# A change to a kernel

A Trainium2 kernel in raw Bass. Each change is traced through the code before it is run; then its result is given, and at the end why.

## The kernel

This version passes the check below. Parts that the changes do not touch are left out, as marked.

~~~python
from collections import namedtuple
from contextlib import ExitStack
import numpy as np
import concourse.bass as bass
from concourse import mybir
ALU = mybir.AluOpType
ACT = mybir.ActivationFunctionType
AX = mybir.AxisListType
F32 = mybir.dt.float32
BF16 = mybir.dt.bfloat16
P = 128
SEQS, L, D = 16, 1024, 256
# ... lines 13 to 30 left out
AH, AD = 16, 16
# ... lines 32 to 55 left out
    for here, after in zip(nums, nums[1:] + [None]):
# ... lines 57 to 183 left out
                                     start=(a == 0), stop=(a == HALVES - 1))
                for a in range(HALVES):
                    last = nc.tensor.matmul(ps[0:SLOTS, 4, 0:D], hsT[:, a, :], whhT[:, a, 2 * D:],
                                            start=(a == 0), stop=(a == HALVES - 1))
                last.then_inc(s.pe, 1)
                for c in range(HALVES):
                    for a in range(HALVES):
                        nc.tensor.matmul(ps[:, 5 + c, 0:D], wv[:, a, c * P:(c + 1) * P], woT[:, a, :],
                                         start=(a == 0), stop=(a == HALVES - 1))
                for a in range(HALVES):
                    last = nc.tensor.matmul(ps[0:SLOTS, 7, 0:D], bvb[:, a, :], woT[:, a, :],
                                            start=(a == 0), stop=(a == HALVES - 1))
                last.then_inc(s.pe, 1)
    clear(nc, s)
def norm_statistics(nc, k, s, settle, x, u):
    pair = slice(2 * u, 2 * u + 2)
    for t in (2 * u, 2 * u + 1):
        last = nc.vector.bn_stats(k.stats[:, t, :], x[:, t, :])
    settle(last)
    for t in (2 * u, 2 * u + 1):
        last = nc.vector.bn_aggr(k.mv[:, t, :], k.stats[:, t, :])
    settle(last)
    nc.vector.tensor_scalar(k.vare[:, pair], k.mv[:, pair, 1], EPS, None, ALU.add).then_inc(s.var, 1)
def inverse_deviations(nc, k, s, pool):
    for u in range(T // 2):
        pair = slice(2 * u, 2 * u + 2)
        pool.wait_ge(s.var, u + 1)
        nc.gpsimd.tensor_tensor(k.rstd[:, pair], k.vare[:, pair], k.mhalf[:, 0:2], ALU.pow).then_inc(s.rstd, 1)
def normalise(nc, k, s, dve, x, u):
    dve.wait_ge(s.rstd, u + 1)
    for t in (2 * u, 2 * u + 1):
        nc.vector.tensor_scalar(k.xn[:, t, 0:D], x[:, t, :], k.mv[:, t, 0:1], k.rstd[:, t:t + 1],
                                ALU.subtract, ALU.mult)
def add_and_normalise(nc, k, s, dve, settle, out):
    for u in range(T // 2):
        dve.wait_ge(s.out, u + 1)
        xs = k.x1[:, 2 * u:2 * u + 2, :].rearrange("p t d -> p (t d)")
        settle(nc.vector.tensor_tensor(xs, xs, out(u), ALU.add))
        norm_statistics(nc, k, s, settle, k.x1, u)
        if u:
            normalise(nc, k, s, dve, k.x1, u - 1)
    normalise(nc, k, s, dve, k.x1, T // 2 - 1)
def turn_normed_pe(nc, k, ps, s):
    for n in range(NB):
        for a in range(HALVES):
            for i in range(BANK // P):
                last = nc.tensor.transpose(ps[:, 4 + HALVES * n + a, i * P:(i + 1) * P],
                                           k.xn[:, n * (BANK // P) + i, a * P:(a + 1) * P], k.ident[:])
            last.then_inc(s.xn_turned, 1)
def turn_normed_act(nc, k, ps, s, act):
    for n in range(NB):
        act.wait_ge(s.xn_turned, HALVES * n + 1)
        nc.scalar.activation(k.xnT[:, 0, n * BANK:(n + 1) * BANK], ps[:, 4 + HALVES * n, :], ACT.Copy).then_inc(s.xn0, 1)
def turn_normed_dve(nc, k, ps, s, dve):
    for n in range(NB):
        dve.wait_ge(s.xn_turned, HALVES * n + 2)
        nc.vector.tensor_copy(k.xnT[:, 1, n * BANK:(n + 1) * BANK], ps[:, 4 + HALVES * n + 1, :]).then_inc(s.xn1, 1)
def first_norm(nc, k, s, io):
    with nc.Block() as block:
        @block.scalar
        def _(act):
            act.wait_ge(io.loaded, 16)
            act.wait_ge(io.stored, 16)
            nc.scalar.activation(k.x1[:].rearrange("p t d -> p (t d)"), k.x0[:].rearrange("p t d -> p (t d)"), ACT.Copy)
        @block.vector
        def _(dve):
            settle = chain_of(dve, s.dve)
            dve.wait_ge(io.loaded, 16)
            for u in range(T // 2):
                norm_statistics(nc, k, s, settle, k.x0, u)
                if u:
                    normalise(nc, k, s, dve, k.x0, u - 1)
            normalise(nc, k, s, dve, k.x0, T // 2 - 1)
        @block.gpsimd
        def _(pool):
            inverse_deviations(nc, k, s, pool)
    nc.sync.sem_clear(range(io.loaded.num, io.stored.num + 1))
    clear(nc, s)
def substitution_tensors(m):
    def two_squares(ap):
# ... lines 264 to 270 stand in the diff
        settle(nc.vector.tensor_tensor(product[:, 0:i, 0:i], block_a[:, i:i + 1, 0:i].to_broadcast([P, i, i]),
                                       X[:, 0:i, 0:i].rearrange("p j c -> p c j"), ALU.mult))
        last = nc.vector.tensor_reduce(X[:, i, 0:i], product[:, 0:i, 0:i], AX.X, ALU.add)
        if i < rows[-1]:
            settle(last)
    return last
def project_and_convolve(nc, k, m, rep, pre, A, bounce, ps, s):
    def channel_major(ap):
        return ap.rearrange("p t d -> p (t d)").rearrange("p (a l) -> p a l", a=HALVES)
    vT, acc = channel_major(m.delta_tm), channel_major(m.ev[:])
    sq = [channel_major(m.local_tm), channel_major(m.mid_tm)]
    outs = [m.kT, vT, m.qT]
    AB = 6
    GRAM = (4, 0, 2, 4)
    BETA, SS = slice(0, T * H), (slice(2 * T * H, 3 * T * H), slice(4 * T * H, 5 * T * H))
    with nc.Block() as block:
        @block.gpsimd
        def _(pool):
            nc.gpsimd.memset(pre[:, :, :, 0:3], 0.0).then_inc(s.padded, 1)
            pool.wait_ge(s.padded, 1)
            nc.gpsimd.memset(rep[:, :, 0:PAD + SHIFTS - 1], 0.0).then_inc(s.padded, 1)
            X = substitution_tensors(m)[2]
            pool.wait_ge(s.sums, 1)
            nc.gpsimd.memset(X, 0.0).then_inc(s.unit, 1)
            pool.wait_ge(s.unit, 1)
            nc.gpsimd.memset(X.rearrange("p i j -> p (i j)")[:, 0:CHUNK * CHUNK:CHUNK + 1], 1.0).then_inc(s.unit, 1)
        @block.sync
        def _(sp):
            sp.wait_ge(s.padded, 2)
            sp.wait_ge(s.silu, 2 * HALVES)
            for sh in range(SHIFTS):
                for g in range(P // CG):
                    sp.dma_start(rep[CG * sh:CG * (sh + 1), g::P // CG, PAD + sh:PAD + L],
                                 vT[CG * g:CG * (g + 1), :, 0:L - sh]).then_inc(s.rep, 16)
            sp.wait_ge(s.a, T)
            for b in range(BLOCKS):
                part = slice(CHUNK * b, CHUNK * (b + 1))
                sp.dma_start(bounce[0, b].rearrange("g r c -> r g c"),
                             by_blocks(A, P)[part, :, part]).then_inc(s.blocks_out, 16)
            sp.wait_ge(s.rep, 16 * SHIFTS * (P // CG))
            sp.wait_ge(s.blocks_out, 16 * BLOCKS)
            block_a = substitution_tensors(m)[0]
            sp.wait_ge(s.turned, T)
            sp.dma_start(block_a, bounce[0].rearrange("b g r c -> (b g) r c")).then_inc(s.blocks, 16)
        @block.tensor
        def _(pe):
            def to_token_major(i):
                pe.wait_ge(s.silu, HALVES * (i + 1))
                if i == 0:
                    pe.wait_ge(s.a, 6)
                for u in range(T // 2):
                    if i == 1:
                        pe.wait_ge(s.tm, u + 1)
                    for j in range(2):
                        for a in range(HALVES):
                            last = nc.tensor.transpose(ps[:, u, j * D + a * P:j * D + (a + 1) * P],
                                                       outs[i][:, a, (2 * u + j) * P:(2 * u + j + 1) * P], k.ident[:])
                    last.then_inc(s.turned, 1)
            def sums_of_squares(i):
                for a in range(HALVES):
                    pe.wait_ge(s.squared, HALVES * i + a + 1)
                    for t in range(T):
                        first = SS[i].start + t * H + 2 * a
                        last = nc.tensor.matmul(ps[:, AB, first:first + 2], sq[i][:, a, t * P:(t + 1) * P], k.ones2[:],
                                                start=False, stop=True, skip_group_check=True)
                last.then_inc(s.sums, 1)
            turn_normed_pe(nc, k, ps, s)
            for i, w in enumerate((k.wk, k.wv, k.wq)):
                for a in range(HALVES):
                    for n in range(NB):
                        u = (i * HALVES + a) * NB + n
                        if u < NB:
                            pe.wait_ge(s.xn0, n + 1)
                            pe.wait_ge(s.xn1, n + 1)
                        if u >= 4:
                            pe.wait_ge(s.pre, u - 3)
                        for c in range(HALVES):
                            last = nc.tensor.matmul(ps[:, u % 4, :], w[:, c, a * P:(a + 1) * P],
                                                    k.xnT[:, c, n * BANK:(n + 1) * BANK],
                                                    start=(c == 0), stop=(c == HALVES - 1))
# ... lines 351 to 414 left out
        def _(dve):
# ... lines 416 to 456 left out
            substitute(nc, dve, settle, m, range(1, EARLY_ROWS))
    clear(nc, s)
def long_convolutions(nc, k, m, rep, TT, bounce, ps, s):
# ... lines 460 to 467 left out
    with nc.Block() as block:
# ... lines 469 to 532 left out
        def _(dve):
            settle = chain_of(dve, s.dve)
            substitute(nc, dve, settle, m, range(EARLY_ROWS, CHUNK)).then_inc(s.inverse, 1)
# ... lines 536 to 1062 left out
                for n in range(NB):
                    act.wait_ge(s.h_ps, n + 1)
                    nc.scalar.activation(hT[:, n * BANK:(n + 1) * BANK], ps[:, n, :], ACT.Gelu,
                                         bias=k.hbias[:, 0:1]).then_inc(s.h, 1)
                act.wait_ge(s.shifted, 1)
                nc.scalar.activation(alpha[:].rearrange("p t n -> p (t n)"), alpha[:].rearrange("p t n -> p (t n)"),
                                     ACT.Exp).then_inc(s.exp, 1)
                for n in range(NB):
                    act.wait_ge(s.at_ps, n + 1)
                    nc.scalar.activation(alphaT[:, n * BANK:(n + 1) * BANK], ps[0:SLOTS, 4 + n, :],
                                         ACT.Copy).then_inc(s.alphat, 1)
                act.wait_ge(s.rz_in, 1)
                nc.scalar.activation(rz[:], rz[:], ACT.Tanh, scale=0.5).then_inc(s.rz, 1)
                act.wait_ge(s.n_in, 1)
                nc.scalar.activation(new[:], new[:], ACT.Tanh).then_inc(s.n, 1)
            @block.vector
            def _(dve):
                settle = chain_of(dve, s.dve)
                turn_normed_dve(nc, k, ps, s, dve)
                dve.wait_ge(s.logits, 1)
                settle(nc.vector.tensor_tensor(lg[:], ps[:, 2, :].rearrange("p (t n) -> p t n", t=T),
                                               k.b2[:].unsqueeze(1).to_broadcast([P, T, SLOTS]), ALU.add))
                settle(nc.vector.tensor_scalar(lg[:], lg[:], k.invtau[:, 0:1], None, ALU.mult))
                for t in range(T):
                    last = nc.vector.max(top[:, t, :], lg[:, t, :])
                settle(last)
                nc.vector.tensor_tensor(alpha[:], lg[:], top[:, :, 0:1].to_broadcast([P, T, SLOTS]),
                                        ALU.subtract).then_inc(s.shifted, 1)
                for t in range(T):
                    last = nc.vector.match_replace(left[:, t, :], top[:, t, :], lg[:, t, :], NEG)
                settle(last)
                settle(nc.vector.tensor_tensor(left[:], left[:], lg[:], ALU.not_equal))
                dve.wait_ge(s.exp, 1)
                settle(nc.vector.tensor_tensor(alpha[:], alpha[:], left[:], ALU.mult))
                settle(nc.vector.tensor_reduce(total[:], alpha[:], AX.X, ALU.add))
                settle(nc.vector.reciprocal(total[:], total[:]))
                nc.vector.tensor_tensor(alpha[:], alpha[:], bc(total[:], SLOTS), ALU.mult).then_inc(s.alpha, 1)
                dve.wait_ge(s.gathered, 1)
                settle(nc.vector.tensor_scalar(wsum[:], ps[0:SLOTS, 3, D:D + 1], 1e-8, None, ALU.add))
                settle(nc.vector.reciprocal(wsum[:], wsum[:]))
                nc.vector.tensor_scalar(gi[:], ps[0:SLOTS, 3, 0:D], wsum[:, 0:1], None, ALU.mult).then_inc(s.gi, 1)
                dve.wait_ge(s.git_ps, 1)
                nc.vector.tensor_copy(giT[:].rearrange("p a n -> p (a n)"), ps[:, 6, 0:HALVES * SLOTS]).then_inc(s.git, 1)
                dve.wait_ge(s.gates, 1)
                nc.vector.tensor_tensor(rz[:], ps[0:SLOTS, 0, :], k.grz[:], ALU.add).then_inc(s.rz_in, 1)
                dve.wait_ge(s.rz, 1)
                settle(nc.vector.tensor_scalar(rz[:], rz[:], 0.5, 0.5, ALU.mult, ALU.add))
                settle(nc.vector.tensor_tensor(mem[:], rz[:, 0:D], k.hn[:], ALU.mult))
                settle(nc.vector.tensor_tensor(mem[:], mem[:], k.bihn[:], ALU.add))
                dve.wait_ge(s.gates, 2)
                nc.vector.tensor_tensor(new[:], ps[0:SLOTS, 1, 0:D], mem[:], ALU.add).then_inc(s.n_in, 1)
                dve.wait_ge(s.n, 1)
                settle(nc.vector.tensor_tensor(mem[:], k.hs[:], new[:], ALU.subtract))
                settle(nc.vector.tensor_tensor(mem[:], mem[:], rz[:, D:2 * D], ALU.mult))
                nc.vector.tensor_tensor(mem[:], mem[:], new[:], ALU.add).then_inc(s.mem, 1)
                dve.wait_ge(s.memt_ps, 1)
                nc.vector.tensor_copy(memT[:].rearrange("p a n -> p (a n)"), ps[:, 6, 0:HALVES * SLOTS]).then_inc(s.memt, 1)
                dve.wait_ge(s.values_ps, 1)
                nc.vector.tensor_tensor(values[:], ps[0:SLOTS, 7, 0:D], k.bvo[:], ALU.add).then_inc(s.values, 1)
                if store is None:
                    add_and_normalise(nc, k, s, dve, settle, lambda u: ps[:, u, :])
                else:
                    for u in range(T // 2):
                        dve.wait_ge(s.out, u + 1)
                        xs = k.x1[:, 2 * u:2 * u + 2, :].rearrange("p t d -> p (t d)")
                        nc.vector.tensor_tensor(xs, xs, ps[:, u, :], ALU.add).then_inc(s.x_out, 1)
            if store is None:
                @block.gpsimd
                def _(pool):
                    inverse_deviations(nc, k, s, pool)
            else:
                @block.sync
                def _(sp):
                    sp.dma_start(k.x0[:], load).then_inc(io.loaded, 16)
                    sp.wait_ge(s.x_out, T // 2)
                    sp.dma_start(store, k.x1[:]).then_inc(io.stored, 16)
    clear(nc, s)
GH = 4
AG = AH // GH
NBUF = 3
# ... lines 1143 to 1149 stand in the diff
def softmax_attention(nc, k, ps, s, stacked):
    with ExitStack() as tmp:
        def sb(name, shape, dt=F32):
            return tmp.enter_context(nc.sbuf_tensor(name, shape, dt))
        qs = sb("sa_qs", [P, NBUF, GH, L], BF16)
        ks = sb("sa_ks", [P, NBUF, GH, L], BF16)
        va = sb("sa_va", [P, T, AH, AD + 1])
        nm = sb("sa_nm", [P, 2, T, GH, 2])
        otm = sb("sa_otm", [P, T, D])
        rec = sb("sa_rec", [P, BANK // P, GH])
        osb = sb("sa_o", [P, BANK])
        mr = sb("sa_mr", [GH, BANK])
        mp = sb("sa_mp", [GH, 2, 3, L], BF16)
        with ExitStack() as early:
            parts = [early.enter_context(nc.sbuf_tensor(f"sa_parts{i}", [P, 3, HALVES, L], BF16)) for i in range(2)]
            pt = early.enter_context(nc.sbuf_tensor("sa_pt", [P, 2, GH, BANK], F32))
            rest = pt[:].rearrange("p b j l -> p (b j) l")
            pe_use, dve_use = [0], [0]
            def take(pe):
                if pe_use[0] >= RING:
                    pe.wait_ge(s.ring_free, pe_use[0] - RING + 1)
                pe_use[0] += 1
                return ps[:, (pe_use[0] - 1) % RING, :]
            def give(dve):
                dve_use[0] += 1
                dve.wait_ge(s.ring_ready, dve_use[0])
                return ps[:, (dve_use[0] - 1) % RING, :]
            def max_pe(pe, g, first, n):
                if first == 0:
                    pe.wait_ge(stacked[g], 16 * 2 * NCOMB * 2)
                    if g == 0:
                        pe.wait_ge(s.rest, 2 * HALVES * NB)
                for t, j, c in PIECES[first:first + n]:
                    bank = take(pe)
                    w = min(BANK, (t + 1) * P - c * BANK)
                    diagonal = c == t * P // BANK
                    last = nc.tensor.matmul(bank[:, 0:w], qs[0:NCOMB * AD, g % NBUF, j, t * P:(t + 1) * P],
                                            ks[0:NCOMB * AD, g % NBUF, j, c * BANK:c * BANK + w],
                                            start=True, stop=not diagonal, skip_group_check=True)
                    if diagonal:
                        last = nc.tensor.matmul(bank[:, w - P:w], k.identb[:, 0:P], k.causal[:], start=False,
                                                stop=True, skip_group_check=True)
                    last.then_inc(s.ring_ready, 1)
            def max_dve(dve, g, first, n):
                for t, j, c in PIECES[first:first + n]:
                    bank = give(dve)
                    w = min(BANK, (t + 1) * P - c * BANK)
                    nc.vector.tensor_reduce(nm[:, g % 2, t, j, c:c + 1], bank[:, 0:w], AX.X, ALU.max,
                                            negate=True).then_inc(s.ring_free, 1)
            def turn_max_pe(pe, g):
                pe.wait_ge(s.nm, g + 1)
                for n in range(NB):
                    bank = take(pe)
                    for i in range(BANK // P):
                        last = nc.tensor.transpose(bank[0:GH, i * P:(i + 1) * P],
                                                   nm[:, g % 2, n * (BANK // P) + i, :, 0], k.ident[:])
                    last.then_inc(s.ring_ready, 1)
            def turn_max_dve(dve, settle, g):
                late = nm[:, g % 2, BANK // P:T]
                dve.wait_ge(s.ring_free, dve_use[0])
                nc.vector.tensor_tensor(late[:, :, :, 0], late[:, :, :, 0], late[:, :, :, 1], ALU.min)\
                    .then_inc(s.nm, 1)
                if g >= 2:
                    dve.wait_ge(s.m_rows, 16 * 3 * (g - 1))
                for n in range(NB):
                    bank = give(dve)
                    cols = slice(n * BANK, (n + 1) * BANK)
                    settle(nc.vector.tensor_copy(mp[:, g % 2, 0, cols], bank[0:GH, :]))
                    nc.vector.tensor_tensor(mr[:], bank[0:GH, :], mp[:, g % 2, 0, cols], ALU.subtract)\
                        .then_inc(s.ring_free, 1)
                    dve.wait_ge(s.ring_free, dve_use[0])
# ... lines 1221 to 1236 stand in the diff
                    last = nc.tensor.matmul(ps[:, RING + j, off:BANK], ks[0:QROWS, g % NBUF, j, kt * P:(kt + 1) * P],
                                            qs[0:QROWS, g % NBUF, j, n * BANK + off:(n + 1) * BANK],
                                            start=True, stop=not diagonal, skip_group_check=True)
                    if diagonal:
                        last = nc.tensor.matmul(ps[:, RING + j, off:off + P], k.identb[:, 0:P], k.causalT[:],
                                                start=False, stop=True, skip_group_check=True)
                    last.then_inc(s.scores, 1)
            def sums_pe(pe, g, st):
                n, kt = STEPS[st]
                off = max(0, kt * P - n * BANK)
                if kt == 0 and g * NB + n:
                    pe.wait_ge(s.o_out, g * NB + n)
                pe.wait_ge(s.exp, (g * len(STEPS) + st + 1) * GH)
                for j in range(GH):
                    head = (j % 2) * (AH // 2) + 2 * g + j // 2
                    last = nc.tensor.matmul(ps[2 * AD * j:2 * AD * j + AD + 1, 7, off:BANK], va[:, kt, head, :],
                                            pt[:, st % 2, j, off:BANK], start=(kt == 0),
                                            stop=(kt == (n + 1) * (BANK // P) - 1), skip_group_check=True)
                last.then_inc(s.sums, 1)
            def turn_sums_pe(pe, g, n):
                pe.wait_ge(s.o_out, g * NB + n + 1)
                bank = take(pe)
                for i in range(BANK // P):
                    last = nc.tensor.transpose(bank[:, i * P:(i + 1) * P], osb[:, i * P:(i + 1) * P], k.ident[:])
                last.then_inc(s.ring_ready, 1)
            def sums_dve(dve, g, n):
                dve.wait_ge(s.sums, g * len(STEPS) + (n + 1) * (BANK // P) + n * (BANK // P))
                nc.vector.tensor_copy(osb[:], ps[:, 7, :]).then_inc(s.o_out, 1)
            def turn_sums_dve(dve, settle, g, n):
                bank = give(dve).rearrange("p (i j c) -> p i j c", i=BANK // P, j=GH)
                settle(nc.vector.reciprocal(rec[:], bank[:, :, :, AD]))
                view = otm[:].rearrange("p t (a h d) -> p t a h d", a=HALVES, h=AH // 2)
                for hl in range(2):
                    last = nc.vector.tensor_tensor(view[:, n * (BANK // P):(n + 1) * (BANK // P), :, 2 * g + hl, :],
                                                   bank[:, :, 2 * hl:2 * hl + 2, 0:AD],
                                                   bc(rec[:, :, 2 * hl:2 * hl + 2], AD), ALU.mult)
                last.then_inc(s.ring_free, 1)
            with nc.Block() as block:
                @block.gpsimd
                def _(pool):
                    for u in range(2 * HALVES * NB):
                        i, a, n = u // (HALVES * NB), u // NB % HALVES, u % NB
                        cols = slice(n * BANK, (n + 1) * BANK)
                        pool.wait_ge(s.second, u + 1)
                        nc.gpsimd.tensor_tensor(parts[i][:, 2, a, cols], rest[:, u, :], parts[i][:, 1, a, cols],
                                                ALU.subtract).then_inc(s.third, 1)
                    pool.wait_ge(s.third, 2 * HALVES * NB)
                    nc.gpsimd.memset(va[:, :, :, AD:AD + 1], 1.0).then_inc(s.const, 1)
                    pool.wait_ge(s.const, 1)
                    nc.gpsimd.memset(ks[NCOMB * AD:QROWS], 1.0).then_inc(s.const, 1)
                @block.tensor
                def _(pe):
                    turn_normed_pe(nc, k, ps, s)
                    for u in range(2 * HALVES * NB):
                        i, a, n = u // (HALVES * NB), u // NB % HALVES, u % NB
                        if u < NB:
                            pe.wait_ge(s.xn0, n + 1)
                            pe.wait_ge(s.xn1, n + 1)
                        if u >= 4:
                            pe.wait_ge(s.rest, u - 3)
                        for c in range(HALVES):
                            last = nc.tensor.matmul(ps[:, u % 4, :], k.wqkvT[:, c, i * D + a * P:i * D + (a + 1) * P],
                                                    k.xnT[:, c, n * BANK:(n + 1) * BANK],
                                                    start=(c == 0), stop=(c == HALVES - 1))
                        last.then_inc(s.qk_ps, 1)
                    for t in range(T):
                        for c in range(HALVES):
                            last = nc.tensor.matmul(ps[:, 4 + t // 2, (t % 2) * D:(t % 2 + 1) * D],
                                                    k.xnT[:, c, t * P:(t + 1) * P], k.wqkvT[:, c, 2 * D:3 * D],
                                                    start=(t % 2 == 0 and c == 0), stop=(c == HALVES - 1),
                                                    skip_group_check=True)
                        if t % 2:
                            last.then_inc(s.v_ps, 1)
                    max_pe(pe, 0, 0, len(PIECES))
# ... lines 1311 to 1328 stand in the diff
                    def part(u, which):
                        i, a, n = u // (HALVES * NB), u // NB % HALVES, u % NB
                        return parts[i][:, which, a, n * BANK:(n + 1) * BANK]
                    turn_normed_act(nc, k, ps, s, act)
                    for u in range(2 * HALVES * NB + 1):
                        if u < 2 * HALVES * NB:
                            act.wait_ge(s.qk_ps, u + 1)
                            nc.scalar.activation(part(u, 0), ps[:, u % 4, :], ACT.Copy).then_inc(s.first, 1)
                        if u:
                            act.wait_ge(s.rest, u)
                            nc.scalar.activation(part(u - 1, 1), rest[:, u - 1, :], ACT.Copy).then_inc(s.second, 1)
                    for u in range(T // 2):
                        act.wait_ge(s.v_ps, u + 1)
                        nc.scalar.activation(va[:, 2 * u:2 * u + 2, :, 0:AD],
                                             ps[:, 4 + u, :].rearrange("p (t h d) -> p t h d", t=2, h=AH),
                                             ACT.Copy).then_inc(s.v_out, 1)
                    act.wait_ge(s.third, 2 * HALVES * NB)
                    for g in range(AG):
                        for st, (n, kt) in enumerate(STEPS):
                            off = max(0, kt * P - n * BANK)
                            gs = g * len(STEPS) + st
                            if gs >= 2:
                                act.wait_ge(s.sums, gs - 1)
                            for j in range(GH):
                                act.wait_ge(s.scores, gs * GH + j + 1)
                                nc.scalar.activation(pt[:, st % 2, j, off:BANK], ps[:, RING + j, off:BANK], ACT.Exp,
                                                     scale=RATIO).then_inc(s.exp, 1)
                @block.vector
                def _(dve):
                    settle = chain_of(dve, s.dve)
                    turn_normed_dve(nc, k, ps, s, dve)
                    for u in range(2 * HALVES * NB):
                        i, a, n = u // (HALVES * NB), u // NB % HALVES, u % NB
                        dve.wait_ge(s.first, u + 1)
                        nc.vector.tensor_tensor(rest[:, u, :], ps[:, u % 4, :],
                                                parts[i][:, 0, a, n * BANK:(n + 1) * BANK], ALU.subtract).then_inc(s.rest, 1)
                    max_dve(dve, 0, 0, len(PIECES))
                    turn_max_dve(dve, settle, 0)
                    for g in range(AG):
                        for st in range(len(STEPS)):
                            if g and st == 0:
# ... lines 1370 to 1383 stand in the diff
                def _(sp):
                    def stack(g):
                        if g >= NBUF:
                            sp.wait_ge(s.scores, (g - NBUF + 1) * len(STEPS) * GH)
                        for i, (dst, src, order) in enumerate(((qs, parts[0], Q_PARTS), (ks, parts[1], K_PARTS))):
                            if g == 0:
                                sp.wait_ge(s.third, (i + 1) * HALVES * NB)
                            for c in range(NCOMB):
                                for hl in range(2):
                                    sp.dma_start(dst[AD * c:AD * (c + 1), g % NBUF, 2 * hl:2 * hl + 2, :],
                                                 src[AD * (2 * g + hl):AD * (2 * g + hl + 1), order[c], :, :])\
                                        .then_inc(stacked[g], 16)
                    def rows(g):
                        sp.wait_ge(s.m_parts, NB * (g + 1))
                        for c in range(3):
                            sp.dma_start(qs[NCOMB * AD + c:NCOMB * AD + c + 1, g % NBUF, :, :],
                                         mp[:, g % 2, c, :]).then_inc(s.m_rows, 16)
                    for g in range(NBUF):
                        stack(g)
                    rows(0)
                    rows(1)
                    for g in range(NBUF, AG):
                        stack(g)
                    for g in range(2, AG):
                        rows(g)
        oT = sb("sa_ot", [P, HALVES, L])
        with nc.Block() as block:
            @block.tensor
            def _(pe):
                for n in range(NB):
                    for a in range(HALVES):
                        for i in range(BANK // P):
                            last = nc.tensor.transpose(ps[:, HALVES * n + a, i * P:(i + 1) * P],
                                                       otm[:, n * (BANK // P) + i, a * P:(a + 1) * P], k.ident[:])
                        last.then_inc(s.turned, 1)
                for t in range(T):
                    n = t // (BANK // P)
                    pe.wait_ge(s.ot0, n + 1)
                    pe.wait_ge(s.ot1, n + 1)
                    for a in range(HALVES):
                        last = nc.tensor.matmul(ps[:, 4 + t // 2, (t % 2) * D:(t % 2 + 1) * D], oT[:, a, t * P:(t + 1) * P],
                                                k.woutT[:, a, :], start=(t % 2 == 0 and a == 0), stop=(a == HALVES - 1),
                                                skip_group_check=True)
                    if t % 2:
                        last.then_inc(s.out, 1)
            @block.scalar
            def _(act):
                for n in range(NB):
                    act.wait_ge(s.turned, HALVES * n + 1)
                    nc.scalar.activation(oT[:, 0, n * BANK:(n + 1) * BANK], ps[:, HALVES * n, :], ACT.Copy).then_inc(s.ot0, 1)
            @block.vector
            def _(dve):
                settle = chain_of(dve, s.out_dve)
                for n in range(NB):
                    dve.wait_ge(s.turned, HALVES * n + 2)
                    nc.vector.tensor_copy(oT[:, 1, n * BANK:(n + 1) * BANK], ps[:, HALVES * n + 1, :]).then_inc(s.ot1, 1)
                add_and_normalise(nc, k, s, dve, settle, lambda u: ps[:, 4 + u, :])
            @block.gpsimd
            def _(pool):
                inverse_deviations(nc, k, s, pool)
        nc.sync.sem_clear(range(stacked[0].num, stacked[-1].num + 1))
        clear(nc, s)
COMMON = "dve var rstd xn_turned xn0 xn1"
SEMS = {
    "io": "loaded stored",
    "ln": "",
    "su": "loaded all_in const prepared hs pe back",
    "pc": "padded proj pre conv silu beta tanh turned tm squared sums ss gram a blocks_out blocks unit rep",
    "lc": "conv evac turned tm zeroed rnorm inverse inverse_out inverse_in",
    "dr": "zeroed products square summed d_products d_square d_summed at_ps at5 at6 y5_ps z x_ps x10 t01 t23 y6_ps y6 t_ps t6 kq attn ks r u_ps u s_ps state o o_out",
    "ro": "feats ft_ps ft h1_ps h1 logits shifted exp",
    "mi": "part mixed weighted scale_in scale square sq_free normed turned ot0 ot1 out",
    "ff": "h_ps h logits shifted exp alpha gathered at_ps alphat gi git_ps git gates rz_in rz n_in n mem memt_ps memt "
          "values_ps values out x_out",
    "sa": "const first second third rest qk_ps v_ps v_out ring_ready ring_free nm m_parts m_rows scores exp sums o_out "
          "turned ot0 ot1 out out_dve",
}
def sequence(nc, k, ps, s, stacked, bounce, store, load):
    with ExitStack() as first:
        def sf(name, shape):
            return first.enter_context(nc.sbuf_tensor(name, shape, F32))
# ... lines 1465 to 1488 left out
def build(nc, w, y):
    with ExitStack() as ctx:
# ... lines 1491 to 1515 left out
        stacked = [ctx.enter_context(nc.semaphore(f"sa_stacked{g}")) for g in range(AG)]
# ... lines 1517 to 1578 left out
~~~

## The check

Each version is built for the chip and then run in the instruction-level simulator with its race detector on. The run must end, and the outputs must be finite and agree with the reference within bounds. A version can fail by a data race, a semaphore race, a deadlock, NaN or inf, wrong values, a read of memory that it has not written, or a refusal by the build. The simulator fills memory that was never written with NaN and refuses most reads of bytes that still belong to an earlier tile.

## Change 1, to the kernel above

~~~diff
--- before.py
+++ after.py
@@ -264,7 +264,7 @@
         flat = ap.rearrange("p t d -> p (t d)").rearrange("p (s i j) -> p s i j", i=CHUNK, j=CHUNK)
         return flat[:, 0], flat[:, 1]
     return two_squares(m.delta_tm) + two_squares(m.local_tm)
-EARLY_ROWS = 16
+EARLY_ROWS = 10
 def substitute(nc, dve, settle, m, rows):
     block_a, product, X, _ = substitution_tensors(m)
     for i in rows:
@@ -1143,7 +1143,8 @@
 RING = 3
 STEPS = [(n, kt) for n in range(NB) for kt in range((n + 1) * (BANK // P))]
 PIECES = [(t, j, c) for t in range(T) for j in range(GH) for c in range(-(-(t + 1) * P // BANK))]
-PER_STEP = len(PIECES) // len(STEPS)
+PER_STEP = 6
+TURN_STEP = len(PIECES) // PER_STEP
 Q_PARTS = (0, 0, 1, 0, 2, 1)
 K_PARTS = (0, 1, 0, 2, 0, 1)
 RATIO = float(AD) ** -0.5
@@ -1221,16 +1222,16 @@
                     settle(nc.vector.tensor_copy(mp[:, g % 2, 1, cols], mr[:]))
                     nc.vector.tensor_tensor(mp[:, g % 2, 2, cols], mr[:], mp[:, g % 2, 1, cols], ALU.subtract)\
                         .then_inc(s.m_parts, 1)
-            def scores_pe(pe, g, st):
+            def scores_pe(pe, g, st, heads):
                 n, kt = STEPS[st]
-                if st == 0:
+                if st == 0 and heads[0] == 0:
                     pe.wait_ge(s.m_rows, 16 * 3 * (g + 1))
                     if g == 0:
                         pe.wait_ge(s.const, 2)
                         pe.wait_ge(s.v_out, T // 2)
                 off = max(0, kt * P - n * BANK)
                 unit = (g * len(STEPS) + st) * GH
-                for j in range(GH):
+                for j in heads:
                     if unit:
                         pe.wait_ge(s.exp, unit - GH + j + 1)
                     diagonal = kt * P >= n * BANK
@@ -1311,18 +1312,24 @@
                     turn_max_pe(pe, 0)
                     for g in range(AG):
                         for st in range(len(STEPS)):
-                            scores_pe(pe, g, st)
+                            ahead = g + 1 < AG and st < TURN_STEP
+                            scores_pe(pe, g, st, (0, 1))
+                            if ahead:
+                                max_pe(pe, g + 1, st * PER_STEP, 2)
+                            scores_pe(pe, g, st, (2, 3))
+                            if ahead:
+                                max_pe(pe, g + 1, st * PER_STEP + 2, 2)
                             if st:
                                 sums_pe(pe, g, st - 1)
-                            if g + 1 < AG:
-                                max_pe(pe, g + 1, st * PER_STEP, PER_STEP)
+                            if ahead:
+                                max_pe(pe, g + 1, st * PER_STEP + 4, PER_STEP - 4)
                             if g and st == 1:
                                 turn_sums_pe(pe, g - 1, 1)
                             if st == BANK // P + 1:
                                 turn_sums_pe(pe, g, 0)
+                            if g + 1 < AG and st == TURN_STEP:
+                                turn_max_pe(pe, g + 1)
                         sums_pe(pe, g, len(STEPS) - 1)
-                        if g + 1 < AG:
-                            turn_max_pe(pe, g + 1)
                     turn_sums_pe(pe, AG - 1, 1)
                 @block.scalar
                 def _(act):
@@ -1370,14 +1377,14 @@
                                 sums_dve(dve, g - 1, 1)
                             if st == BANK // P:
                                 sums_dve(dve, g, 0)
-                            if g + 1 < AG:
+                            if g + 1 < AG and st < TURN_STEP:
                                 max_dve(dve, g + 1, st * PER_STEP, PER_STEP)
                             if g and st == 1:
                                 turn_sums_dve(dve, settle, g - 1, 1)
                             if st == BANK // P + 1:
                                 turn_sums_dve(dve, settle, g, 0)
-                        if g + 1 < AG:
-                            turn_max_dve(dve, settle, g + 1)
+                            if g + 1 < AG and st == TURN_STEP:
+                                turn_max_dve(dve, settle, g + 1)
                     sums_dve(dve, AG - 1, 1)
                     turn_sums_dve(dve, settle, AG - 1, 1)
                 @block.sync
~~~

### Trace

1. The diff in order.
 - `EARLY_ROWS` goes from 16 to 10. This moves rows 10 to 15 of `substitute` from `project_and_convolve` to `long_convolutions`. It touches X, `product` and `block_a`.
 - `PER_STEP` becomes 6, and `TURN_STEP = len(PIECES) // PER_STEP` is new.
 - `scores_pe` takes `heads`. It touches banks `RING + j` and the `m_rows`, `const`, `v_out`, `exp` and `scores` semaphores.
 - The PE loop puts two ring pieces after heads 0,1, two after heads 2,3 and two after `sums_pe`. `turn_max_pe` moves to `st == TURN_STEP`.
 - The DVE loop gates `max_dve` by `st < TURN_STEP` and moves `turn_max_dve` to the same step. It touches `ring_ready`, `ring_free`, `nm` and `mp`.

2. Constants. `nm` has T on its third axis and L is 1024 with P = 128, so T = 8. BANK is one bank of 512 fp32, so NB = 2. STEPS holds 4 + 8 = 12 entries. PIECES holds 4 tiles * 4 heads * 1 plus 4 * 4 * 2 = 48. The old PER_STEP was 48 // 12 = 4. The new one is 6, so TURN_STEP = 8 and steps 0 to 7 cover 48 pieces exactly. No piece is lost or repeated: step 7 gives firsts 42, 44 and 46 with n = 2 each.

3. EARLY_ROWS. The early block runs rows 1 to 9 and the later one 10 to 31; `two_squares` splits T * D = 2048 into two squares, so CHUNK = 32. Can a row be used before it is written? Row i reads `X[:, 0:i, 0:i]`, and `if i < rows[-1]: settle(last)` settles every row but the last of each range. The last row of the early range, now 9 instead of 15, is followed by the end of the Block and `clear(nc, s)`. The later range ends in `.then_inc(s.inverse, 1)`. Rows 10 to 15 use smaller extents of `product` than row 31. The later block's other accesses are left out, so nothing against this change shows in print.

4. `scores_pe` with heads. Calls (0, 1) and (2, 3) cover j = 0..3 once each in the same order, so `scores` still counts gs * 4 + j + 1 and matches the Activation wait. The start waits sit under `heads[0] == 0`; the second call at step 0 follows on the same queue. For g = 0, st = 0, `unit` is 0 and no `exp` wait is made. For st = 4, `unit` is 16 and head 0 waits `exp` >= 13, which step 3 supplies. That closes.

5. Order of ring uses. PE for one step: pieces 0..1, 2..3, 4..5, then `turn_sums_pe` at st 1 (g > 0) or st 5, then the turn of the maxima at st 8. DVE: six pieces, then the turn at st 1 or 5, then the maxima turn at st 8. The k-th `take` therefore meets the k-th `give`, and the bank indices agree.

6. Does the ring's depth still suffice where DVE stops for something else? `RING = 3`, and `take` waits `s.ring_free >= pe_use[0] - RING + 1` before handing out a bank. PE can be three uses ahead of DVE; the fourth needs one freed by DVE within the same stretch.

7. Steps 0 to 3 of g = 0. Before the loop the ring has 48 pieces plus 2 turns = 50 uses, all freed by DVE once `turn_max_dve(…, 0)` ends. DVE has no stop in steps 0 to 3, since `if g and st == 0` is false at g = 0. At step 0 the PE takes uses 50 and 51 between the head calls, and DVE answers each with `max_dve`. `max_pe(pe, 1, 0, 2)` waits for `stacked[1]`, which `stack(1)` supplies before any wait on the loop's `scores`. After four steps, 50 + 24 = 74 uses are taken and 74 freed.

8. Step 4 on DVE. The printed context has `if st == BANK // P: sums_dve(dve, g, 0)` before `max_dve(dve, g + 1, st * PER_STEP, PER_STEP)`. `sums_dve` begins `dve.wait_ge(s.sums, g * len(STEPS) + (n + 1) * (BANK // P) + n * (BANK // P))`. With g = 0, n = 0 this is `sums` >= 4. DVE frees no ring bank of step 4 until that wait passes, so `ring_free` stays at 74.

9. Step 4 on PE. Each `sums_pe` adds one to `sums`, and `sums_pe(pe, g, st - 1)` runs once per step from st = 1. By the end of step 3, steps 0, 1 and 2 are summed: `sums` = 3. The fourth increment comes from `sums_pe(pe, 0, 3)`, issued within step 4 after both `max_pe` calls of two pieces. The takes:
 - pe_use = 74: waits `ring_free` >= 72, passes.
 - pe_use = 75: waits >= 73, passes.
 - Heads 2 and 3 are issued; their `exp` waits are 15 and 16, supplied from step 3.
 - pe_use = 76: waits >= 74, passes.
 - pe_use = 77: waits >= 75, while the counter is at 74.

10. Can anything else raise `ring_free` to 75? The increments stand only in `max_dve`, in `turn_max_dve` and in `turn_sums_dve`, all on DVE and all behind the stopped `sums_dve`. Can anything else raise `sums` to 4? Only `sums_pe`, behind the stopped `take` in the PE program. The Trainium skill's overview page says each engine runs its own instruction stream and synchronizes only through semaphores. Matmuls also start and complete in program order, so no later `sums` matmul passes the wait. DVE waits for PE and PE for DVE.

11. Did the old order have this cycle? It issued all four heads, then `sums_pe`, then four pieces. `sums` therefore reached 4 before the first ring take of step 4, and DVE went on to free banks. The interleaving puts four takes in front of the sum with only three banks.

12. Other stops. At g = 1, st = 0, `sums_dve(dve, 0, 1)` waits `sums` >= 12, issued after the previous loop body and ahead of new takes; that one would close. The turn at st 8 has only two takes and DVE is free there. Moving it earlier makes `m_rows` waits easier to meet. No unordered access appears before step 4: Activation still gates `pt` by `sums` >= gs - 1, and `sums_pe` still waits for `exp`.

13. Weighing. The cycle at g = 0, st = 4 depends on counts alone, not on timing, so every schedule reaches it. It lies in the first group of the attention block, and nothing found earlier fails. The forecast is a hang with PE at `ring_free` >= 75 and DVE at `sums` >= 4.

Verdict before the run: it deadlocks (chance of passing: 3 in 100).

### Result

The version deadlocked.

~~~text
DeadlockException: Deadlock detected!
simulate(): machine quiescent with 52 timeline(s) still parked — deadlock:
  core 0 I-3137: parked on SemWait { wait: SyncWait { sync_type: semaphore, id: 225, ant_name: Some("sa_ring_free"), wait_mode: sem_ge_imm, wait_value: Some(75), wait_reg: None }, receive_overhead_ns: 29 }
  core 0 I-4310: parked on SemWait { wait: SyncWait { sync_type: semaphore, id: 231, ant_name: Some("sa_sums"), wait_mode: sem_ge_imm, wait_value: Some(4), wait_reg: None }, receive_overhead_ns: 4 }
  core 0 I-4881: parked on SemWait { wait: SyncWait { sync_type: semaphore, id: 231, ant_name: Some("sa_sums"), wait_mode: sem_ge_imm, wait_v
~~~

## Trying a fix

Steps 8 to 10 found this cycle. `sa_ring_free` 75 is TensorE's fourth take in step 4. `sa_sums` 4 fits both VectorE's `sums_dve` and Activation's `gs` = 5; I-4310 names neither, and I-4881's value is cut. At most `RING` = 3 takes may precede `sums_pe`.

~~~diff
--- before.py
+++ after.py
@@ -1319,9 +1319,9 @@
                             scores_pe(pe, g, st, (2, 3))
                             if ahead:
-                                max_pe(pe, g + 1, st * PER_STEP + 2, 2)
+                                max_pe(pe, g + 1, st * PER_STEP + 2, 1)
                             if st:
                                 sums_pe(pe, g, st - 1)
                             if ahead:
-                                max_pe(pe, g + 1, st * PER_STEP + 4, PER_STEP - 4)
+                                max_pe(pe, g + 1, st * PER_STEP + 3, PER_STEP - 3)
                             if g and st == 1:
                                 turn_sums_pe(pe, g - 1, 1)
~~~

In step 4 the takes before `sums_pe` wait for `ring_free` 72, 73 and 74, and VectorE has supplied 74. `sums` then reaches 4, which releases VectorE and Activation. Pieces 2 + 1 + 3 still make six in the same order. Later groups also enter step 4 with every earlier use freed or due. The turns at steps 1, 5 and 8 meet in order. The remaining risk is a race in the later groups, which the hang hid. Chance of passing: 90 in 100.

The patched version passed the check.

The run confirms that three takes before `sums_pe` let step 4 proceed, and no race or second fault shows; the patched version was not run on a chip. The patch cures the cycle. It gives up one ring piece ahead of the sum in steps 1 to 7, though only step 4 of a group needs that; step 0 issues no sum. Placing `sums_pe` directly after heads 2 and 3 is another place to mend.

## Why change 1 failed

A ring take waits until the use three before it has been freed. So, where VectorE awaits a sum before it frees another bank, TensorE may make, ahead of that sum, at most `RING` of the takes that VectorE frees only after its wait. The rule comes from the wait in `take` and the order of `sums_dve` and `max_dve`. Before the change, `sums_pe` stood ahead of all the takes of its step. Engines synchronize only through semaphores, so a chip would hang too (not run).

The trace in hindsight. The forecast of a deadlock was right. Steps 8 to 10 decided it, and they hold. Steps 2 and 3 rested on sizes inferred around left-out lines (T, BANK, NB, CHUNK), and the result agrees with the counts of 50 and 74 that follow from T, BANK and NB. Step 3 left the later block of `substitute` open because its other accesses are left out. The patched version keeps `EARLY_ROWS = 10`, so that doubt is settled for the check. Step 12 judged the `st == TURN_STEP` move harmless, and the patched version keeps it as well.

To carry over. When producer work on a ring is interleaved differently on one engine, look at each semaphore increment that the consumer engine awaits ahead of its own frees, and count the takes that are issued before that increment and freed only after the consumer's wait. Compare that count with the ring's depth at every step where the consumer stops for something else.
